# A change to a kernel

A Trainium2 kernel in raw Bass for eight cores. Each change is traced through the code before it is run; then its result is given, and at the end why.

## The inputs

From the reference program:

~~~python
kernel_name = 'mk_recurrent_d1_jaxref_1024_29ab9c'
~~~

The reference program's inputs, by name, type and shape, before any split over the cores:

~~~text
L0_attn_x: float32 [8, 2048, 1024]
L0_attn_win_f: float32 [4096, 1024]
L0_attn_wconv_f: float32 [2048, 1, 4]
L0_attn_bconv_f: float32 [2048]
L0_attn_wx_f: float32 [96, 2048]
L0_attn_wdt_f: float32 [2048, 64]
L0_attn_bdt_f: float32 [2048]
L0_attn_Alog_f: float32 [2048, 16]
L0_attn_Dp_f: float32 [2048]
L0_attn_wout_f: float32 [1024, 2048]
L0_attn_win_b: float32 [4096, 1024]
L0_attn_wconv_b: float32 [2048, 1, 4]
L0_attn_bconv_b: float32 [2048]
L0_attn_wx_b: float32 [96, 2048]
L0_attn_wdt_b: float32 [2048, 64]
L0_attn_bdt_b: float32 [2048]
L0_attn_Alog_b: float32 [2048, 16]
L0_attn_Dp_b: float32 [2048]
L0_attn_wout_b: float32 [1024, 2048]
L0_attn_wproj: float32 [1024, 2048]
L0_attn_bproj: float32 [1024]
L0_ffn_W1: float32 [4096, 1024]
L0_ffn_b1: float32 [4096]
L0_ffn_W2: float32 [1024, 4096]
L0_ffn_b2: float32 [1024]
~~~

## The kernel

This version passes the check below. Parts that the changes do not touch are left out, as marked.

~~~python
import math
from collections import defaultdict
from contextlib import ExitStack
import numpy as np
import concourse.bass as bass
import concourse.mybir as mybir
from concourse.bass_utils import run_bass_kernel_spmd
F32 = mybir.dt.float32
BF16 = mybir.dt.bfloat16
AF = mybir.ActivationFunctionType
ALU = mybir.AluOpType
AX = mybir.AxisListType.X
P = 128
T, D, E, NS, RK, FF = 2048, 1024, 2048, 16, 64, 4096
TC = 512
NCH = T // TC
NET = E // P
NKD = D // P
NFT = FF // P
GN = 4
NG = NS // GN
NSTEP = 2 * NCH * NET
# ... lines 23 to 27 left out
NQ = 56
FARAWAY = 1e36
YB, MU, MC, MB = 4, 5, 6, 7
def info(s):
    j, et = divmod(s, NET)
# ... lines 33 to 40 left out
def carried(s):
    return s < NSTEP and info(s)[0] % NCH != 0
def carry_out(s):
    return info(s)[0] % NCH != NCH - 1
def fix_no(s):
# ... lines 46 to 51 stand in the diff
    return MC if s <= NSTEP - LEAD + 2 else MU
WSEQ = [("u", a) for a in range(NET)] + [("z", 0)]
for _s in range(NSTEP):
    WSEQ += [("u", a) for a in u_tiles(_s)]
    if _s + 1 < NSTEP:
        WSEQ.append(("z", _s + 1))
# ... lines 58 to 64 left out
    j, et, fwd, c, half = info(idx)
# ... lines 66 to 91 left out
        self.out_no = {}
        self.G = -1
# ... lines 94 to 328 left out
def build_program():
# ... lines 330 to 334 left out
    for s_ in "fb":
# ... lines 336 to 341 left out
        din(f"alog_{s_}", (P, NET * NS))
# ... lines 343 to 348 left out
    def scr(name, shape):
        return nc.dram_tensor(name, list(shape), BF16, kind="Internal").ap()
    winq = scr("winq", (2, 2 * NET, P, D))
    diagq = scr("diagq", (2 * NET, P, 640))
    bc_scr = scr("bc_scr", (4, NS * TC))
    y_scr = scr("y_scr", (2 * NET, P, T))
    wp_scr = scr("wp_scr", (NKD, P, 2 * NET, P))
# ... lines 356 to 362 stand in the diff
            return ctx.enter_context(nc.sbuf_tensor(name, [rows, cols], dt))
        def sem(name):
            return ctx.enter_context(nc.semaphore(name))
        def sems(name, k):
# ... lines 367 to 373 stand in the diff
        relu_done = sem("relu_done")
        consts_set, stats_done, normed, diag_done, a_done, cb2_done, du_done, diagB0_done, scanned, \
            c_done, gated, capped, total_done, product_done = (
                sem(n) for n in ("consts_set", "stats_done", "normed", "diag_done", "a_done",
                                 "cb2_done", "du_done", "diagB0_done", "scanned", "c_done", "gated",
                                 "capped", "total_done", "product_done"))
        far_set, b_done, pc_done, acar_done, carry_added, zeroed = (
            sem(n) for n in ("far_set", "b_done", "pc_done", "acar_done", "carry_added",
                             "zeroed"))
        ld_const, ld_alog, ld_id, ld_wx, ld_wdt = (
            sem(n) for n in ("ld_const", "ld_alog", "ld_id", "ld_wx", "ld_wdt"))
        ld_x = sems("ld_x", 10)
        st_diag = sems("st_diag", 12)
        ld_w0 = sems("ld_w0_", NET)
        ld_win, ld_winc, st_win = sems("ld_win", 3), sems("ld_winc", 3), sems("st_win", 3)
        st_cast = sems("st_cast", 8)
        ld_slab, ld_slabc = sems("ld_slab", 2), sems("ld_slabc", 2)
# ... lines 391 to 397 stand in the diff
        st_ev = sems("st_ev", 2)
        ld_gx, st_out = sems("ld_gx", 3), sems("st_out", 3)
        ld_half = st_diag[0:4]
        xn = sb("xn", NKD * T)
        Bsl = sb("Bsl", 5 * GN * TC)
        Csl = sb("Csl", 5 * GN * TC)
# ... lines 404 to 411 left out
        duT = sb("duT", 2 * TC)
        hb = sb("hb", 4 * GN * TC)
        hcar = sb("hcar", NET * NS, F32)
        acx = sb("acx", 2 * NS, F32)
        acar = sb("acar", 2 * NS)
# ... lines 417 to 427 left out
        ident = sb("ident", P)
# ... lines 429 to 437 left out
        ps = ctx.enter_context(nc.psum_tensor("ps", [P, 8 * TC], F32))
# ... lines 439 to 444 left out
        bT = gacc[:, 0:4 * NS]
        def bank(i):
            return ps[:, i * TC:(i + 1) * TC]
        def ring(t, n, k):
            return t[:, (n % k) * TC:(n % k + 1) * TC]
# ... lines 450 to 459 left out
        def win_sl(i):
            if i < 10:
                return Bsl[:, i * D:(i + 1) * D]
            if i < NET:
                return Csl[:, (i - 10) * D:(i - 9) * D]
# ... lines 465 to 468 left out
        def hb_sl(G):
            return hb[:, (G % 4) * 2048:(G % 4 + 1) * 2048]
        def hb_half(G, p_):
            return hb_sl(G)[:, p_ * 1024:(p_ + 1) * 1024]
        def ring5(t, q):
            return t[:, (q % 5) * 2048:(q % 5 + 1) * 2048]
        def diagB_sl(j, g):
# ... lines 476 to 486 stand in the diff
            return acar[:, s % 2 * NS:s % 2 * NS + NS]
# ... lines 488 to 496 left out
        def out_x(n):
            if n < 3 * NKD:
                return ring(xo, n, 3)
# ... lines 500 to 502 left out
            return xn[:, dm * T + 3 * TC:dm * T + 4 * TC]
# ... lines 504 to 515 stand in the diff
            uses[bk] += 1
            turn[what] = (bk, uses[bk])
# ... lines 518 to 523 left out
            bk, k = turn[what]
            e.wait_ge(free[bk], k)
# ... lines 526 to 536 stand in the diff
            w, m = divmod(i, 64)
            return 96 * w + (m + 1 if m < 32 else 32 + 2 * (m - 31))
        def tensor_program(pe):
            def project(kind, idx, bk):
# ... lines 541 to 549 left out
                for k in range(NKD):
                    mm = pe.matmul(out=bank(bk), lhsT=win_sl(i)[:, k * P:(k + 1) * P],
                                   rhs=xn_sl(k, c), start=(k == 0), stop=(k == NKD - 1))
                mm.then_inc(full[bk], 1)
            def turn_x(i, bk):
                pe.wait_ge(normed, i + 1)
                take(pe, bk, ("turn", i))
                pb = bank(bk).bitcast(BF16)
                for k in range(NKD):
                    tr = pe.transpose(out=pb[:, k * P:(k + 1) * P],
                                      in_=xnt(i)[:, k * P:(k + 1) * P], identity=ident[:])
                tr.then_inc(full[bk], 1)
            def convolve(a, bk):
# ... lines 563 to 572 left out
                for sft in range(4):
# ... lines 574 to 578 left out
                    mm = pe.matmul(out=o, lhsT=dg, rhs=i, start=(sft == 0),
                                   stop=(sft == 3 and not halo))
                    if halo and sft > 0:
# ... lines 582 to 586 left out
                        mm = pe.matmul(out=o, lhsT=dg, rhs=i, start=False, stop=(sft == 3))
                mm.then_inc(full[bk], 1)
            def dt_b_c(j, bk):
# ... lines 590 to 593 left out
                for et in range(NET):
                    mm = pe.matmul(out=bank(bk)[0:96, :], lhsT=wx[:, et * 96:(et + 1) * 96],
                                   rhs=ring(uring, j * NET + et, UR), start=(et == 0),
                                   stop=(et == NET - 1))
                mm.then_inc(full[bk], 1)
            def delta_in(s):
# ... lines 600 to 605 left out
                pe.matmul(out=bank(bk), lhsT=wdt[:, et * P:(et + 1) * P],
                          rhs=ring(dbc, j, 2)[0:RK, :], start=True, stop=True).then_inc(full[bk], 1)
            def times_b(G):
                s, g = divmod(G, NG)
                if s >= NSTEP:
                    return
                j, et = divmod(s, NET)
                cr = carried(s)
                if g == 0:
                    taken_out(pe, "duT", s)
                if et == 0:
                    if j == 0:
                        pe.wait_ge(diagB0_done, g + 1)
                    else:
                        pe.wait_ge(ld_D[g % 2], d_turn(j, g))
                if G >= 1:
                    pe.wait_ge(scanned, 2 * G - 1)
                else:
                    pe.wait_ge(free[0], uses[0])
                    pe.wait_ge(free[1], uses[1])
                if cr and g == 0:
                    pe.wait_ge(acar_done, fix_no(s) + 1)
                for k in range(4):
                    for n in range(2):
                        i = 2 * k + n
                        mm = pe.matmul(out=ps[:, n * TC + k * P:n * TC + (k + 1) * P],
                                       lhsT=ring(duT, s, 2)[:, k * P:(k + 1) * P],
                                       rhs=diagB_sl(j, g)[:, i * P:(i + 1) * P],
                                       start=(k == 0), stop=(k == 3 and not cr))
                if cr:
                    for n in range(2):
                        t0 = n * TC + first(s)
                        a0 = GN * g + n
# ... lines 639 to 644 stand in the diff
                pb = bank(MU).bitcast(BF16)
                for k in range(4):
                    tr = pe.transpose(out=pb[:, k * P:(k + 1) * P],
                                      in_=ring(du, s, 2)[:, k * P:(k + 1) * P], identity=ident[:])
                if j is not None:
                    taken_out(pe, "dbc", j)
                    for k in range(4):
                        tr = pe.transpose(out=pb[:, TC + k * 96:TC + (k + 1) * 96],
                                          in_=ring(dbc, j, 2)[0:96, k * P:(k + 1) * P],
                                          identity=ident[0:96, 0:96])
                tr.then_inc(full[MU], 1)
            def sum_states(G):
                s, g = divmod(G, NG)
                if g == 0:
                    pe.wait_ge(ld_dd[s % 2], 16 * (s // 2 + 1))
                    if s >= 1:
# ... lines 661 to 668 stand in the diff
                mm.then_inc(y_summed, 1)
            def units(s, g):
                for what, *v in plan.units[s, g]:
                    if what == "wp":
# ... lines 673 to 677 left out
                        for k in range(NKD):
                            o = k * TC + (et % 4) * P
                            q = h_ * 8192 + k * D + hf * TC
                            mm = pe.matmul(out=bank(MB), lhsT=slab_sl(i)[:, o:o + P],
                                           rhs=big[:, q:q + TC], start=(k == 0),
                                           stop=(k == NKD - 1))
                        mm.then_inc(full[MB], 1)
                    elif what == "ffn1":
# ... lines 686 to 689 left out
                        for k in range(NKD):
                            o = k * TC + (ft % 4) * P
                            mm = pe.matmul(out=bank(MB), lhsT=slab_sl(i)[:, o:o + P],
                                           rhs=xn_sl(k, c), start=(k == 0), stop=(k == NKD - 1))
                        mm.then_inc(full[MB], 1)
                    elif what == "ffn2":
# ... lines 696 to 701 left out
                        for ft in range(8 * part, 8 * part + 8):
                            mm = pe.matmul(out=bank(MB), lhsT=slab_sl(i)[:, ft * P:(ft + 1) * P],
                                           rhs=ring(big, ft, NFT), start=(ft == 0),
                                           stop=(ft == NFT - 1))
                        if part == 3:
                            mm.then_inc(full[MB], 1)
                    elif what == "out":
# ... lines 709 to 716 left out
                        for k in range(8 * part, 8 * part + 8):
                            mm = pe.matmul(out=bank(bk), lhsT=slab_sl(i)[:, k * P:(k + 1) * P],
                                           rhs=ring(big, k, 32), start=(k == 0), stop=(k == 31))
                        if part == 3:
                            mm.then_inc(full[bk], 1)
# ... lines 722 to 724 left out
                    elif what == "half":
# ... lines 726 to 730 left out
                        for k in range(8 * part, 8 * part + 8):
                            mm = pe.matmul(out=bank(MB), lhsT=half_sl(dm)[:, k * P:(k + 1) * P],
                                           rhs=ring(big, k, 32), start=(k == 0),
                                           stop=(k == NET - 1))
                        if part == 1:
                            mm.then_inc(full[MB], 1)
# ... lines 737 to 765 left out
            times_b(0)
            delta_in(1)
            for s in range(NSTEP):
# ... lines 769 to 777 left out
                times_b(G0 + 1)
                units(s, 0)
                if s >= 1:
                    sum_states(G0 - 1)
                if s + 2 < NSTEP:
# ... lines 783 to 788 stand in the diff
                for a, bk in zip(us, (MU, MB)):
                    project("u", a, bk)
# ... lines 791 to 795 left out
                times_b(G0 + 3)
# ... lines 797 to 804 left out
                times_b(G0 + 4)
# ... lines 806 to 809 left out
            for dm in range(NKD):
# ... lines 811 to 815 left out
                if dm == 2:
                    pe.wait_ge(scanned, 2 * NSTEP * NG)
                take(pe, bk, ("last", dm))
                for k in range(NET):
# ... lines 820 to 824 left out
                    mm = pe.matmul(out=bank(bk), lhsT=half_sl(m)[:, k * P:(k + 1) * P], rhs=r,
                                   start=(k == 0), stop=(k == NET - 1))
                mm.then_inc(full[bk], 1)
# ... lines 828 to 832 left out
        def scalar_program(act):
            def rstd(c):
                act.wait_ge(stats_done, 8 * c + 8 + c)
                r = lnst[:, 96 + 4 * c:100 + 4 * c]
                act.activation(out=r, in_=mv[:, 8 * c + 1:8 * c + 8:2], func=AF.Ln,
                               bias=cst[:, 0:1]).then_inc(rstd_done, 1)
                act.wait_ge(rstd_done, 2 * c + 1)
                act.activation(out=r, in_=r, func=AF.Exp, scale=-0.5).then_inc(rstd_done, 1)
            def put_x(i):
                bk = turn["turn", i][0]
                complete(act, "turn", i)
                act.activation(out=xn[:].rearrange("p (k t) -> p k t", k=NKD)
                               [:, :, i * P:(i + 1) * P],
                               in_=bank(bk).bitcast(BF16).rearrange("p (k t) -> p k t", k=NKD),
                               func=AF.Copy).then_inc(free[bk], 1)
            def put_u(a):
# ... lines 849 to 853 left out
                op = act.activation(out=ring(uraw, a, 2), in_=bank(bk), func=AF.Copy)
                if j % NCH != NCH - 1:
                    src = bank(bk)[:, TC - 3:TC] if fwd else bank(bk)[:, 0:3]
                    op = act.activation(out=tail_sl(j, et), in_=src, func=AF.Copy)
                op.then_inc(free[bk], 1)
            def silu_u(a):
# ... lines 860 to 862 left out
                if a >= UR:
                    act.wait_ge(dskipped, a - UR + 1)
                    act.wait_ge(du_done, a - UR + 1)
                act.activation(out=ring(uring, a, UR), in_=bank(bk), func=AF.Silu,
                               bias=cb[:, half * 32 + et:half * 32 + et + 1]).then_inc(free[bk], 1)
            def silu_z(s):
# ... lines 869 to 872 left out
                act.activation(out=ring(zb, s, 2), in_=bank(bk), func=AF.Silu) \
                    .then_inc(free[bk], 1)
            def put_dbc(j):
                bk = turn["dbc", j][0]
                complete(act, "dbc", j)
                if j >= 1:
                    complete(act, "delta", j * NET - 1 - NET if j > 1 else 0)
# ... lines 880 to 893 stand in the diff
                                   in_=pb[:, TC:TC + 4 * 96].rearrange("p (k n) -> p k n", k=4)
                                   [:, :, RK:RK + NS], func=AF.Copy).then_inc(bT_done, 1)
                act.activation(out=ring(duT, s, 2), in_=pb[:, 0:TC], func=AF.Copy).then_inc(free[MU], 1)
            def delta_exp(s):
# ... lines 898 to 900 left out
                if s >= 1:
                    act.wait_ge(delta_done, s)
                if 2 <= s < NQ + 2:
                    act.activation(out=spe[:], in_=bank(bk), func=AF.Exp,
# ... lines 905 to 909 left out
                act.activation(out=bank(bk), in_=bank(bk), func=AF.Relu, scale=-1.0,
                               bias=cb2[:, half * NET + et:half * NET + et + 1]) \
                    .then_inc(relu_done, 1)
                act.wait_ge(relu_done, s + 1 if s < 2 else s - NQ + 1)
                act.activation(out=spe[:], in_=bank(bk), func=AF.Exp, scale=-1.0,
                               bias=cst[:, 3:4]).then_inc(free[bk], 1)
            def delta_ln(s):
                if 2 <= s < NQ + 2:
                    act.wait_ge(capped, s - 1)
# ... lines 919 to 922 left out
                if carried(s):
                    t0 = first(s)
                    act.activation(out=dt0[:, s % 3:s % 3 + 1], in_=spe[:, t0:t0 + 1],
                                   func=AF.Ln, bias=1.0).then_inc(dt0_done, 1)
                act.activation(out=ring(delta, s, 3), in_=spe[:], func=AF.Ln, bias=1.0) \
                    .then_inc(delta_done, 1)
            def carry_factor(s):
                j, et, fwd, c, half = info(s)
                k = fix_no(s)
                act.wait_ge(dt0_done, k + 1)
                if k >= 2:
                    act.wait_ge(acar_done, k - 1)
                act.activation(out=acx_sl(s), in_=A_sb[:, half * 256 + et * NS:
                                                       half * 256 + (et + 1) * NS],
                               func=AF.Exp, scale=dt0[:, s % 3:s % 3 + 1]).then_inc(acx_done, 1)
            def decay(G, p_):
                s, g = divmod(G, NG)
                if s >= NSTEP:
                    return
                j, et, fwd, c, half = info(s)
# ... lines 943 to 965 stand in the diff
                    complete(act, *unit)
                    if what in ("wp", "ffn2"):
# ... lines 968 to 970 left out
                    if what == "wp":
                        op = act.activation(out=ring(ev, n, 2), in_=bank(MB), func=AF.Copy)
                    elif what == "ffn1":
                        c, ft = v
                        op = act.activation(out=ring(big, ft, NFT), in_=bank(MB), func=AF.Relu,
                                            bias=bcols[:, ft:ft + 1])
                    elif what == "ffn2":
                        c, dm = v
                        op = act.activation(out=ring(ev, n, 2), in_=bank(MB), func=AF.Silu,
                                            bias=bcols[:, NFT + dm:NFT + dm + 1])
                    else:
                        dm = v[0]
                        op = act.activation(out=part_sl(dm), in_=bank(MB), func=AF.Identity,
                                            bias=bcols[:, NFT + NKD + dm:NFT + NKD + dm + 1])
                    op.then_inc(free[MB], 1)
            def sweep(s, slot):
                for what, *v in plan.sweep[s, slot]:
                    if what == "abs":
# ... lines 989 to 991 left out
                        act.activation(out=q_sl(i), in_=q_sl(i), func=AF.Abs,
                                       accum_out=gacc[:, 32 * w + m:32 * w + m + 1]) \
                            .then_inc(swept, 1)
                    elif what == "scale":
# ... lines 996 to 1000 left out
                        act.activation(out=q_sl(i), in_=q_sl(i), func=AF.Identity,
                                       scale=gacc[:, 68 + w:69 + w], bias=cst[:, 1:2]) \
                            .then_inc(swept, 1)
                    elif what == "sign":
                        m = v[0]
                        i = m // 32 * 64 + 32 + m % 32
                        act.wait_ge(swept, swept_by(i) - 1)
                        if m >= 2:
                            act.wait_ge(st_q[m % 2], 16 * (m // 2))
                        act.activation(out=qout[:, (i % 2) * D:(i % 2 + 1) * D], in_=q_sl(i),
                                       func=AF.Sign, bias=cst[:, 2:3]).then_inc(swept, 1)
# ... lines 1012 to 1025 left out
            act.activation(out=A_sb[:], in_=A_sb[:], func=AF.Exp).then_inc(a_exp, 1)
# ... lines 1027 to 1044 left out
            decay(0, 0)
            decay(1, 0)
# ... lines 1047 to 1049 left out
            for s in range(NSTEP):
# ... lines 1051 to 1055 left out
                decay(G0, 1)
# ... lines 1057 to 1064 left out
                if s in (1, 2):
                    rstd(s + 1)
                    for i in range(4 * s + 4, 4 * s + 8):
# ... lines 1068 to 1079 stand in the diff
                decay(G0 + 2, 1)
                evac(s, "1b")
# ... lines 1082 to 1085 left out
                if s + 2 < NSTEP:
                    delta_ln(s + 2)
                    if carried(s + 2):
                        carry_factor(s + 2)
                sweep(s, "2")
                decay(G0 + 4, 0)
                keep_carry(G0 + 2)
                decay(G0 + 3, 1)
                evac(s, "2")
                if jd is not None and jd < 2 * NCH - 1:
# ... lines 1096 to 1101 stand in the diff
                for i in range(4 * c, 4 * c + 4):
                    dve.wait_ge(ld_x[i % 10], 16 * (i // 10 + 1))
# ... lines 1104 to 1113 left out
                dve.wait_ge(rstd_done, 2 * c + 2)
# ... lines 1115 to 1125 left out
            def diag(i):
# ... lines 1127 to 1130 left out
                dve.tensor_mul(out=diag_sl(i).rearrange("p (k t) -> p k t", k=5),
                               in0=ident[:].unsqueeze(1).broadcast_to([P, 5, P]),
                               in1=cw[:, i * 5:(i + 1) * 5].unsqueeze(2)
                               .broadcast_to([P, 5, P])).then_inc(diag_done, 1)
            def diag_b0(g):
                complete(dve, "u", 2 * g + 1)
                dve.tensor_mul(
                    out=diagB_sl(0, g).rearrange("p (k n t) -> p k n t", k=4, n=2),
                    in0=ident[:].unsqueeze(1).unsqueeze(1).broadcast_to([P, 4, 2, P]),
                    in1=bT.rearrange("p (k n) -> p k n", k=4)[:, :, GN * g:GN * g + 2]
                    .unsqueeze(3).broadcast_to([P, 4, 2, P])).then_inc(diagB0_done, 1)
            def delta_u(s):
                dve.wait_ge(delta_done, s + 1)
                taken_out(dve, "conv", s)
                dve.tensor_mul(out=ring(du, s, 2), in0=ring(delta, s, 3), in1=ring(uring, s, UR)) \
                    .then_inc(du_done, 1)
            def scan(G, p_):
                s, g = divmod(G, NG)
                h = hb_half(G, p_)
                a = ps[:, p_ * 1024:(p_ + 1) * 1024]
# ... lines 1151 to 1171 stand in the diff
                if s % NET == 0:
                    dve.wait_ge(ld_C[q % 5], 16 * (q // 5 + 1))
                dve.tensor_mul(out=hb_half(G, 1), in0=hb_half(G, 1),
                               in1=ring5(Csl, q)[:, 1024:2048]).then_inc(c_done, 1)
            def gate(s):
                dve.wait_ge(y_summed, NG * s + NG)
# ... lines 1178 to 1180 left out
                dve.tensor_mul(out=ring(yb, s, 2), in0=bank(YB), in1=ring(zb, s, 2)) \
                    .then_inc(gated, 1)
            def cap(s):
                taken_out(dve, "delta", s)
                dve.tensor_scalar(out=spe[:], in0=spe[:], scalar1=math.exp(SPCAP), scalar2=None,
                                  op0=ALU.min).then_inc(capped, 1)
            def out_add(n, bk):
# ... lines 1188 to 1192 left out
                dve.tensor_add(out=out_x(n), in0=bank(bk).bitcast(BF16)[:, 0:TC], in1=out_x(n)) \
                    .then_inc(free[bk], 1)
            def units(s, g):
                for what, *v in plan.units[s, g]:
                    if what == "tail":
# ... lines 1198 to 1202 left out
                        dve.scalar_tensor_tensor(
                            out=ring(pst, n, 3), in0=bank(bk),
                            scalar=bcols[:, NFT + NKD + dm:NFT + NKD + dm + 1],
                            in1=ring(gst, n, 3), op0=ALU.add, op1=ALU.mult).then_inc(free[bk], 1)
# ... lines 1207 to 1209 left out
            def total(s, slot):
                for what, *v in plan.sweep[s, slot]:
                    if what == "total":
                        w = v[0]
                        dve.wait_ge(swept, swept_by(64 * w + 31))
# ... lines 1215 to 1235 left out
            dve.wait_ge(a_exp, 1)
# ... lines 1237 to 1256 left out
            dve.wait_ge(bT_done, 1)
# ... lines 1258 to 1296 left out
            for dm in range(NKD):
# ... lines 1298 to 1305 left out
                dve.tensor_mul(out=ring(pst, n, 3), in0=part_sl(dm), in1=last_g(dm)) \
# ... lines 1307 to 1310 left out
        def gpsimd_program(pool):
# ... lines 1312 to 1334 left out
            def far(s):
                t0 = first(s)
                pool.wait_ge(du_done, s + 1)
# ... lines 1338 to 1344 stand in the diff
                if g == 0:
                    pool.wait_ge(du_done, s + 1)
                if s % NET == 0:
                    pool.wait_ge(ld_B[q % 5], 16 * (q // 5 + 1))
                if G >= 4:
                    pool.wait_ge(y_summed, G - 3)
                pool.tensor_mul(out=hb_half(G, 1).rearrange("p (n t) -> p n t", n=2),
                                in0=ring(du, s, 2).unsqueeze(1).broadcast_to([P, 2, TC]),
                                in1=bcast_sl(j, g).rearrange("p (n t) -> p n t", n=2)) \
                    .then_inc(b_done, 1)
                if carried(s):
                    t0 = 2 * TC + first(s)
                    o = hb_sl(G)[:, t0:t0 + TC + 1:TC]
# ... lines 1358 to 1364 stand in the diff
                s, g = divmod(G, NG)
# ... lines 1366 to 1378 stand in the diff
                pool.tensor_mul(out=acar_sl(s), in0=acx_sl(s),
                                in1=hcar[:, et * NS:(et + 1) * NS]).then_inc(acar_done, 1)
# ... lines 1381 to 1383 left out
            pool.dma_start(out=ident[:], in_=dr["identity"]).then_inc(ld_id, 16)
            cast_slab(0)
            cast_slab(1)
            pool.memset(ring5(Csl, 4), 0.0).then_inc(zeroed, 1)
# ... lines 1388 to 1396 left out
            times_b(0)
            times_b(1)
            for s in range(NSTEP):
# ... lines 1400 to 1409 left out
                times_c(G0 - 1)
                times_b(G0 + 2)
                drip(G0 + 1)
                if more:
                    far(s + 1)
# ... lines 1415 to 1427 stand in the diff
                    complete(pool, "dbc", NCH - 1)
                    pool.dma_start(out=wx[:].rearrange("p (k m) -> p k m", k=NET),
# ... lines 1430 to 1433 left out
            times_c(NSTEP * NG - 1)
        def sync_program(sp):
# ... lines 1436 to 1461 left out
            def load_diagc(a):
                if NET <= a < NSTEP:
# ... lines 1464 to 1467 left out
                    sp.dma_start(out=ring(diagc, a, 2), in_=diagq[i][:, 0:512]) \
                        .then_inc(ld_dc[a % 2], 16)
            def load_diagd(s):
                if s < NSTEP:
# ... lines 1472 to 1474 left out
                    if s >= 2:
                        sp.wait_ge(dskipped, s - 1)
                    sp.dma_start(out=diagd[:, (s % 2) * P:(s % 2 + 1) * P],
                                 in_=diagq[i][:, 512:640]).then_inc(ld_dd[s % 2], 16)
# ... lines 1479 to 1485 stand in the diff
                                        g * 2048 + 1024:(g + 1) * 2048]
                             .unsqueeze(1).broadcast_to([1, P, 1024])).then_inc(ld_B[q % 5], 16)
            def load_d(j, g):
                q = j * NG + g
                if q >= 5:
                    sp.wait_ge(b_product,
                               (j if g else j - 1) * NET * NG - NG + (g - 1) % NG + 1)
# ... lines 1493 to 1507 stand in the diff
                             .unsqueeze(1).broadcast_to([1, P, 2048])).then_inc(ld_C[q % 5], 16)
            def spread_bc(j):
                o = (j % 2) * TC
                taken_out(sp, "dbc", j)
                if j >= 2:
                    for q in range((j - 2) * NG, (j - 1) * NG):
                        sp.wait_ge(ld_B[q % 5], 16 * (q // 5 + 1))
                        sp.wait_ge(ld_C[q % 5], 16 * (q // 5 + 1))
                sp.dma_start(out=bc_scr[2 * (j % 2):2 * (j % 2) + 1, :],
                             in_=dbc[RK:RK + NS, o:o + TC]).then_inc(st_bc[j % 2], 16)
                sp.dma_start(out=bc_scr[2 * (j % 2) + 1:2 * (j % 2) + 2, :],
                             in_=dbc[RK + NS:RK + 2 * NS, o:o + TC]).then_inc(st_bc[j % 2], 16)
                load_c(j, 0)
# ... lines 1521 to 1532 stand in the diff
                sp.dma_start(out=y_scr[half * NET + et][:, c * TC:(c + 1) * TC],
                             in_=ring(yb, s, 2)).then_inc(st_y[s % 2], 16)
# ... lines 1535 to 1546 left out
            def load_half(m):
# ... lines 1548 to 1550 left out
                elif m < 12:
# ... lines 1552 to 1589 left out
            def evac(s, slot):
                for unit in plan.evac[s, slot]:
# ... lines 1592 to 1601 left out
                    else:
                        _, c, dm = unit
                        sp.dma_start(out=g_scr[c, dm], in_=ring(ev, n, 2)).then_inc(st_ev[n % 2], 16)
            def units(s, g):
                for what, *v in plan.units[s, g]:
                    if what == "load":
# ... lines 1608 to 1612 left out
                        sp.dma_start(out=ring(gst, n, 3), in_=g_scr[c, dm]).then_inc(ld_gx[n % 3], 16)
# ... lines 1614 to 1629 left out
            def sweep(s, slot):
                for what, *v in plan.sweep[s, slot]:
                    if what == "load":
# ... lines 1633 to 1644 left out
                        if Q_PREV[i] is not None:
                            sp.wait_ge(swept, swept_by(Q_PREV[i]))
                        sp.dma_start(out=dst, in_=src).then_inc(ld_q[q_place(i)], 16)
                    elif what == "sign":
# ... lines 1649 to 1652 left out
                        sp.wait_ge(swept, swept_by(i))
# ... lines 1654 to 1679 left out
            for g in range(NG):
                load_b(0, g)
# ... lines 1682 to 1689 left out
            for s in range(NSTEP):
                G0 = s * NG
                j = s // NET
                us = u_tiles(s)
                jd = coming(s, 13)
# ... lines 1695 to 1701 stand in the diff
                group(G0)
                evac(s, "silu")
                evac(s, "0")
                if last_et:
                    load_b(j + 1, 2)
                    load_d(j + 1, 1)
                    store_dg(j + 1, 3, 0)
# ... lines 1709 to 1711 left out
                if soon:
                    load_b(j + 1, 0)
# ... lines 1714 to 1721 stand in the diff
                sweep(s, "1")
                units(s, 1)
                if last_et:
                    store_dg(j + 1, 3, 1)
# ... lines 1726 to 1730 left out
                    load_slab("u", a)
                if jd == 2 * NCH - 1:
# ... lines 1733 to 1747 stand in the diff
                group(G0 + 3)
                if jd is not None and jd < 2 * NCH - 1:
# ... lines 1750 to 1754 left out
                sweep(s, "3b")
                if jd is not None:
                    store_dg(jd, 0, 0)
                if soon:
                    store_dg(j + 1, 2, 1)
                if last_et:
                    load_d(j + 1, 3)
                    load_c(j + 1, 2)
                    load_c(j + 1, 3)
                sweep(s, "fill")
# ... lines 1765 to 1831 left out
~~~

## The check

Each version is built for the chip and then run in the instruction-level simulator with its race detector on. The run must end, and the outputs must be finite and agree with the reference within bounds. A version can fail by a data race, a semaphore race, a deadlock, NaN or inf, wrong values, a read of memory that it has not written, or a refusal by the build. The simulator fills memory that was never written with NaN and refuses most reads of bytes that still belong to an earlier tile.

## Change 1, to the kernel above

~~~diff
--- before.py
+++ after.py
@@ -46,6 +46,24 @@
     return s - NET if s < NCH * NET else s - 2 * NET
 def out_no(s):
     return s if s < (NCH - 1) * NET else s - NET
+PE_GROUPS = (1,)
+PE_CHUNKS = range(1, 6)
+def whole(G):
+    s, g = divmod(G, NG)
+    return 0 <= s < NSTEP and g in PE_GROUPS and s // NET in PE_CHUNKS
+WHOLE_TO = [0]
+SPLIT_CARRY_TO = [0]
+KEPT_EARLY_TO = [0]
+for _G in range(NSTEP * NG):
+    WHOLE_TO.append(WHOLE_TO[-1] + whole(_G))
+    KEPT_EARLY_TO.append(KEPT_EARLY_TO[-1] + (carry_out(_G // NG) and whole(_G)))
+    SPLIT_CARRY_TO.append(SPLIT_CARRY_TO[-1] + (carried(_G // NG) and not whole(_G)))
+def whole_no(G):
+    return WHOLE_TO[G + 1]
+def split_no(G):
+    return G + 1 - WHOLE_TO[G + 1]
+def pc_no(G):
+    return G + 1 + WHOLE_TO[G + 1]
 def first(s):
     return 0 if info(s)[2] else TC - 1
 def delta_bank(s):
@@ -356,7 +374,7 @@
     w1q = scr("w1q", (NKD, P, NKD, TC))
     w2q = scr("w2q", (NKD, P, NFT, P))
     g_scr = scr("g_scr", (NCH, NKD, P, TC))
-    dg_scr = scr("dg_scr", (NG, P * 1025))
+    dg_scr = scr("dg_scr", (NG + len(PE_GROUPS), P * 1025))
     plan = Plan()
     with ExitStack() as ctx:
         def sb(name, cols, dt=BF16, rows=P):
@@ -367,7 +385,8 @@
             return [sem(f"{name}{i}") for i in range(k)]
         full, free = (
             [sem(f"{n}{i}") if i != YB else None for i in range(8)] for n in ("full", "free"))
-        dskipped, y_summed, b_product = (sem(n) for n in ("dskipped", "y_summed", "b_product"))
+        dskipped, y_summed, b_product, b_second = (
+            sem(n) for n in ("dskipped", "y_summed", "b_product", "b_second"))
         exp_hb, exp_ps, delta_done, dt0_done, acx_done, carry_a, bT_done, swept, rstd_done, \
             a_exp = (sem(n) for n in ("exp_hb", "exp_ps", "delta_done", "dt0_done", "acx_done",
                                       "carry_a", "bT_done", "swept", "rstd_done", "a_exp"))
@@ -391,7 +410,7 @@
         ld_big, ld_bigc = sems("ld_big", 2), sems("ld_bigc", 2)
         ld_dc, ld_dd = sems("ld_dc", 2), sems("ld_dd", 2)
         st_bc = sems("st_bc", 2)
-        st_zero, st_dg = sem("st_zero"), sems("st_dg", NG)
+        st_zero, st_dg = sem("st_zero"), sems("st_dg", NG + len(PE_GROUPS))
         ld_B, ld_D, ld_C = sems("ld_B", 5), sems("ld_D", 2), sems("ld_C", 5)
         st_y = sems("st_y", 2)
         ld_q, st_q = sems("ld_q", 3), sems("st_q", 2)
@@ -476,11 +495,13 @@
             return ring5(Bsl, j * NG + g)[:, 0:1024]
         def bcast_sl(j, g):
             return ring5(Bsl, j * NG + g)[:, 1024:2048]
-        def dg_tile(g):
-            return dg_scr[g, 0:P * 1024].rearrange("(p c) -> p c", p=P)
+        def dg_no(g, p_):
+            return NG + PE_GROUPS.index(g) if p_ else g
+        def dg_tile(g, p_):
+            return dg_scr[dg_no(g, p_), 0:P * 1024].rearrange("(p c) -> p c", p=P)
         def dg_diag(g, n):
-            return dg_scr[g].rearrange("(t c) -> t c", c=1025)[:, 0:1024] \
-                .rearrange("t (k m c) -> m k t c", k=4, m=2)[n, :, :, 0]
+            return dg_scr[dg_no(g, n // 2)].rearrange("(t c) -> t c", c=1025)[:, 0:1024] \
+                .rearrange("t (k m c) -> m k t c", k=4, m=2)[n % 2, :, :, 0]
         def acx_sl(s):
             return acx[:, s % 2 * NS:s % 2 * NS + NS]
         def acar_sl(s):
@@ -504,12 +525,13 @@
         def x_view(c, dm):
             return dr["x"][c * TC:(c + 1) * TC, dm * P:(dm + 1) * P] \
                 .rearrange("(q p) f -> p q f", p=P)
-        def h_last(G):
+        def h_last(G, n0, n1):
             o = TC - 1 if info(G // NG)[2] else 0
-            return hb_sl(G)[:, o:o + (GN - 1) * TC + 1:TC]
-        def h_keep(G):
+            return hb_sl(G)[:, o + n0 * TC:o + (n1 - 1) * TC + 1:TC]
+        def h_keep(G, n0, n1):
             s, g = divmod(G, NG)
-            return hcar[:, s % NET * NS + g * GN:s % NET * NS + (g + 1) * GN]
+            o = s % NET * NS + g * GN
+            return hcar[:, o + n0:o + n1]
         turn = {}
         uses = [0] * 8
         def take(pe, bk, what):
@@ -526,11 +548,10 @@
         def d_turn(j, g):
             return 16 * (2 * (j - 1) + g // 2 + 1)
         def carry_no(G):
-            s, g = divmod(G, NG)
-            return NG * fix_no(s) + g + 1
+            return SPLIT_CARRY_TO[G + 1]
         def keep_no(G):
             s, g = divmod(G, NG)
-            return NG * out_no(s) + g + 1
+            return NG * out_no(s) + g + 1 + KEPT_EARLY_TO[G + 1]
         def x_turn(k):
             return 16 * len(range(k, 16, 10))
         def swept_by(i):
@@ -639,6 +660,30 @@
                         mm = pe.matmul(out=ps[:, t0:t0 + 1], lhsT=ident[:],
                                        rhs=acar_sl(s)[:, a0:a0 + 1], start=False, stop=True)
                 mm.then_inc(b_product, 1)
+            def times_b_second(G):
+                if not whole(G):
+                    return
+                s, g = divmod(G, NG)
+                j, et = divmod(s, NET)
+                q = j * NG + g
+                cr = carried(s)
+                if et == 0:
+                    pe.wait_ge(ld_B[q % 5], 16 * (q // 5 + 1))
+                pe.wait_ge(scanned, 2 * G)
+                for k in range(4):
+                    for n in range(2):
+                        i = 2 * k + n
+                        mm = pe.matmul(out=ps[:, (2 + n) * TC + k * P:(2 + n) * TC + (k + 1) * P],
+                                       lhsT=ring(duT, s, 2)[:, k * P:(k + 1) * P],
+                                       rhs=bcast_sl(j, g)[:, i * P:(i + 1) * P],
+                                       start=(k == 0), stop=(k == 3 and not cr))
+                if cr:
+                    for n in range(2):
+                        t0 = (2 + n) * TC + first(s)
+                        a0 = GN * g + 2 + n
+                        mm = pe.matmul(out=ps[:, t0:t0 + 1], lhsT=ident[:],
+                                       rhs=acar_sl(s)[:, a0:a0 + 1], start=False, stop=True)
+                mm.then_inc(b_second, 1)
             def turn_du(s, j):
                 pe.wait_ge(du_done, s + 1)
                 take(pe, MU, ("duT", s))
@@ -661,8 +706,8 @@
                         pe.wait_ge(gated, s)
                     pe.matmul(out=bank(YB), lhsT=diagd[:, (s % 2) * P:(s % 2 + 1) * P],
                               rhs=ring(uring, s, UR), start=True, stop=False).then_inc(dskipped, 1)
-                pe.wait_ge(pc_done, G + 1)
-                pe.wait_ge(c_done, G + 1)
+                pe.wait_ge(pc_done, pc_no(G))
+                pe.wait_ge(c_done, split_no(G))
                 for n in range(GN):
                     mm = pe.matmul(out=bank(YB), lhsT=ident[:], rhs=ring(hb_sl(G), n, GN),
                                    start=False, stop=(g == NG - 1 and n == GN - 1))
@@ -783,6 +828,7 @@
                     delta_in(s + 2)
                 if more:
                     turn_du(s + 1, None)
+                times_b_second(G0 + 1)
                 times_b(G0 + 2)
                 total(s, "1")
                 units(s, 1)
@@ -880,14 +926,16 @@
                 if j >= 2:
                     act.wait_ge(st_bc[j % 2], 32 * (j // 2))
                 if j >= 3:
-                    for g in range(NG):
-                        act.wait_ge(st_dg[g], 32 * (j - 2))
+                    for d_ in range(len(st_dg)):
+                        act.wait_ge(st_dg[d_], 32 * (j - 2))
                 act.activation(out=ring(dbc, j, 2)[0:96, :], in_=bank(bk)[0:96, :],
                                func=AF.Copy).then_inc(free[bk], 1)
             def put_du(s, j):
                 complete(act, "duT", s)
                 if s >= 2:
                     act.wait_ge(b_product, NG * (s - 1))
+                    if whole_no(NG * (s - 1) - 1):
+                        act.wait_ge(b_second, whole_no(NG * (s - 1) - 1))
                 pb = bank(MU).bitcast(BF16)
                 if j is not None:
                     act.activation(out=bT.rearrange("p (k n) -> p k n", k=4),
@@ -943,23 +991,33 @@
                 if g == 0 and p_ == 0:
                     act.wait_ge(delta_done, s + 1)
                     act.wait_ge(far_set, s + 1)
-                if p_ == 0 and G >= 4:
+                in_hb = p_ == 0 or whole(G)
+                if in_hb and G >= 4:
                     act.wait_ge(y_summed, G - 3)
-                if p_ == 1 and G >= 1:
+                elif in_hb:
+                    pass
+                elif p_ == 1 and G >= 1:
                     act.wait_ge(scanned, 2 * G)
                 elif p_ == 1:
                     act.wait_ge(free[2], uses[2])
                     act.wait_ge(free[3], uses[3])
                 for n in (2 * p_, 2 * p_ + 1):
                     col = half * 256 + et * NS + g * GN + n
-                    act.activation(out=bank(n) if p_ else ring(hb_sl(G), n, GN),
+                    act.activation(out=ring(hb_sl(G), n, GN) if in_hb else bank(n),
                                    in_=ring(delta, s, 3), func=AF.Exp,
                                    scale=A_sb[:, col:col + 1]) \
-                        .then_inc(exp_ps if p_ else exp_hb, 1)
+                        .then_inc(exp_hb if in_hb else exp_ps, 1)
             def keep_carry(G):
                 if G >= 0 and carry_out(G // NG):
+                    n0 = 2 if whole(G) else 0
                     act.wait_ge(scanned, 2 * G + 2)
-                    act.activation(out=h_keep(G), in_=h_last(G), func=AF.Copy).then_inc(carry_a, 1)
+                    act.activation(out=h_keep(G, n0, GN), in_=h_last(G, n0, GN), func=AF.Copy) \
+                        .then_inc(carry_a, 1)
+            def keep_first(G):
+                if whole(G) and carry_out(G // NG):
+                    act.wait_ge(scanned, 2 * G + 1)
+                    act.activation(out=h_keep(G, 0, 2), in_=h_last(G, 0, 2), func=AF.Copy) \
+                        .then_inc(carry_a, 1)
             def evac(s, slot):
                 for unit in plan.evac[s, slot]:
                     what, *v = unit
@@ -1068,12 +1126,14 @@
                         put_x(i)
                 decay(G0 + 2, 0)
                 keep_carry(G0)
-                decay(G0 + 1, 1)
+                if not whole(G0 + 1):
+                    decay(G0 + 1, 1)
                 evac(s, "1")
                 if s + 2 < NSTEP:
                     delta_exp(s + 2)
                 if more:
                     put_du(s + 1, None)
+                keep_first(G0 + 1)
                 sweep(s, "1")
                 decay(G0 + 3, 0)
                 keep_carry(G0 + 1)
@@ -1096,6 +1156,8 @@
                     put_dbc(jd)
                 sweep(s, "3")
                 decay(G0 + 5, 0)
+                if whole(G0 + 5):
+                    decay(G0 + 5, 1)
                 sweep(s, "3b")
         def vector_program(dve):
             def stats(c):
@@ -1151,21 +1213,28 @@
                 if not info(s)[2]:
                     h, a = h[:, ::-1], a[:, ::-1]
                 if p_ == 0:
-                    dve.wait_ge(exp_hb, 2 * G + 2)
+                    dve.wait_ge(exp_hb, 2 * (G + 1 + whole_no(G - 1)))
                     dve.wait_ge(b_product, G + 1)
                     d0, d1 = h, a
                 else:
-                    dve.wait_ge(exp_ps, 2 * G + 2)
-                    if carried(s):
-                        dve.wait_ge(carry_added, carry_no(G))
+                    if whole(G):
+                        dve.wait_ge(exp_hb, 2 * (G + 1 + whole_no(G)))
+                        dve.wait_ge(b_second, whole_no(G))
+                        d0, d1 = h, a
                     else:
-                        dve.wait_ge(b_done, G + 1)
-                    d0, d1 = a, h
+                        dve.wait_ge(exp_ps, 2 * split_no(G))
+                        if carried(s):
+                            dve.wait_ge(carry_added, carry_no(G))
+                        else:
+                            dve.wait_ge(b_done, split_no(G))
+                        d0, d1 = a, h
                 dve.tensor_tensor_scan(out=h, data0=d0, data1=d1, initial=0.0, op0=ALU.mult,
                                        op1=ALU.add).then_inc(scanned, 1)
             def times_c(G):
                 s, g = divmod(G, NG)
                 q = s // NET * NG + g
+                if whole(G):
+                    return
                 if carry_out(s):
                     dve.wait_ge(carry_a, keep_no(G))
                 dve.wait_ge(scanned, 2 * G + 2)
@@ -1338,7 +1407,7 @@
                 pool.memset(ring(delta, s, 3)[:, t0:t0 + 1], FARAWAY).then_inc(far_set, 1)
             def times_b(G):
                 s, g = divmod(G, NG)
-                if s >= NSTEP:
+                if s >= NSTEP or whole(G):
                     return
                 j = s // NET
                 q = j * NG + g
@@ -1358,7 +1427,7 @@
                     a0 = GN * g + 2
                     if g == 0:
                         pool.wait_ge(acar_done, fix_no(s) + 1)
-                    pool.wait_ge(b_done, G + 1)
+                    pool.wait_ge(b_done, split_no(G))
                     pool.tensor_add(out=o, in0=o, in1=acar_sl(s)[:, a0:a0 + 2]) \
                         .then_inc(carry_added, 1)
             def times_c(G):
@@ -1366,13 +1435,25 @@
                 q = s // NET * NG + g
                 if G < 0:
                     return
-                pool.wait_ge(c_done, G + 1)
+                pool.wait_ge(c_done, split_no(G))
+                if whole(G):
+                    pool.wait_ge(scanned, 2 * G + 1)
                 if carry_out(s):
-                    pool.wait_ge(carry_a, keep_no(G))
+                    pool.wait_ge(carry_a, keep_no(G) - whole(G))
                 if s % NET == 0:
                     pool.wait_ge(ld_C[q % 5], 16 * (q // 5 + 1))
                 pool.tensor_mul(out=hb_half(G, 0), in0=hb_half(G, 0),
                                 in1=ring5(Csl, q)[:, 0:1024]).then_inc(pc_done, 1)
+            def times_c_second(G):
+                s, g = divmod(G, NG)
+                q = s // NET * NG + g
+                if s < NQ:
+                    pool.wait_ge(capped, s + 1)
+                pool.wait_ge(scanned, 2 * G + 2)
+                if carry_out(s):
+                    pool.wait_ge(carry_a, keep_no(G))
+                pool.tensor_mul(out=hb_half(G, 1), in0=hb_half(G, 1),
+                                in1=ring5(Csl, q)[:, 1024:2048]).then_inc(pc_done, 1)
             def carry_in(s):
                 et = s % NET
                 pool.wait_ge(acx_done, fix_no(s) + 1)
@@ -1415,13 +1496,22 @@
                     if carried(s + 1):
                         carry_in(s + 1)
                 times_c(G0)
-                times_b(G0 + 3)
+                if whole(G0 + 1):
+                    times_c(G0 + 1)
+                else:
+                    times_b(G0 + 3)
                 casts(s, "1")
                 drip(G0 + 2)
-                times_c(G0 + 1)
-                times_b(G0 + 4)
+                if whole(G0 + 1):
+                    times_c_second(G0 + 1)
+                    times_b(G0 + 3)
+                else:
+                    times_c(G0 + 1)
+                    times_b(G0 + 4)
                 drip(G0 + 3)
                 times_c(G0 + 2)
+                if whole(G0 + 1):
+                    times_b(G0 + 4)
                 times_b(G0 + 5)
                 casts(s, "3")
                 if s == NCH * NET - LEAD:
@@ -1479,7 +1569,15 @@
             def load_b(j, g):
                 q = j * NG + g
                 if q >= 5:
-                    sp.wait_ge(b_done, (j if g else j - 1) * NET * NG - NG + (g - 1) % NG + 1)
+                    G = (j if g else j - 1) * NET * NG - NG + (g - 1) % NG
+                    if whole(G):
+                        sp.wait_ge(b_second, whole_no(G))
+                    else:
+                        sp.wait_ge(b_done, split_no(G))
+                if whole(j * NET * NG + g):
+                    sp.wait_ge(st_dg[dg_no(g, 1)], 32 * j)
+                    sp.dma_start(out=bcast_sl(j, g), in_=dg_tile(g, 1)).then_inc(ld_B[q % 5], 16)
+                    return
                 sp.wait_ge(st_bc[j % 2], 32 * (j // 2 + 1))
                 sp.dma_start(out=bcast_sl(j, g),
                              in_=bc_scr[2 * (j % 2):2 * (j % 2) + 1,
@@ -1493,15 +1591,15 @@
                 sp.wait_ge(st_dg[g], 32 * j)
                 if d_turn(j, g) > 16:
                     sp.wait_ge(ld_D[g % 2], d_turn(j, g) - 16)
-                sp.dma_start(out=diagB_sl(j, g), in_=dg_tile(g)).then_inc(ld_D[g % 2], 16)
+                sp.dma_start(out=diagB_sl(j, g), in_=dg_tile(g, 0)).then_inc(ld_D[g % 2], 16)
             def load_c(j, g):
                 q = j * NG + g
                 if q == 4:
-                    sp.wait_ge(st_zero, 16 * NG)
+                    sp.wait_ge(st_zero, 16 * len(st_dg))
                 if q >= 5:
                     G = (j if g else j - 1) * NET * NG - NG + (g - 1) % NG
-                    sp.wait_ge(c_done, G + 1)
-                    sp.wait_ge(pc_done, G + 1)
+                    sp.wait_ge(c_done, split_no(G))
+                    sp.wait_ge(pc_done, pc_no(G))
                 sp.wait_ge(st_bc[j % 2], 32 * (j // 2 + 1))
                 sp.dma_start(out=ring5(Csl, q),
                              in_=bc_scr[2 * (j % 2) + 1:2 * (j % 2) + 2, g * 2048:(g + 1) * 2048]
@@ -1521,12 +1619,15 @@
             def store_dg(j, g, n):
                 o = (j % 2) * TC
                 if j == 1:
-                    sp.wait_ge(st_zero, 16 * NG)
+                    sp.wait_ge(st_zero, 16 * len(st_dg))
+                elif n < 2:
+                    sp.wait_ge(ld_D[g % 2], d_turn(j - 1, g))
                 else:
-                    sp.wait_ge(ld_D[g % 2], d_turn(j - 1, g))
+                    q = (j - 1) * NG + g
+                    sp.wait_ge(ld_B[q % 5], 16 * (q // 5 + 1))
                 n0 = RK + GN * g + n
                 sp.dma_start(out=dg_diag(g, n), in_=dbc[n0:n0 + 1, o:o + TC],
-                             allow_slow_non_contiguous=True).then_inc(st_dg[g], 16)
+                             allow_slow_non_contiguous=True).then_inc(st_dg[dg_no(g, n // 2)], 16)
             def store_y(s):
                 j, et, fwd, c, half = info(s)
                 sp.wait_ge(gated, s + 1)
@@ -1695,7 +1796,8 @@
                 soon = coming(s, 14) is not None
                 last_et = s % NET == NET - 1 and j + 1 < 2 * NCH
                 if last_et:
-                    load_b(j + 1, 1)
+                    if not whole(G0 + NG + 1):
+                        load_b(j + 1, 1)
                     load_d(j + 1, 0)
                 if soon:
                     store_dg(j + 1, 0, 1)
@@ -1714,8 +1816,8 @@
                     store_dg(j + 1, 1, 0)
                 if s == 3:
                     sp.wait_ge(zeroed, 1)
-                    for g in range(NG):
-                        sp.dma_start(out=dg_tile(g), in_=ring5(Csl, 4)[:, 0:1024]) \
+                    for g, p_ in [(g, 0) for g in range(NG)] + [(g, 1) for g in PE_GROUPS]:
+                        sp.dma_start(out=dg_tile(g, p_), in_=ring5(Csl, 4)[:, 0:1024]) \
                             .then_inc(st_zero, 16)
                 group(G0 + 1)
                 evac(s, "1")
@@ -1733,15 +1835,21 @@
                     spread_bc(jd)
                 if soon:
                     store_dg(j + 1, 1, 1)
+                    if whole(G0 + 2 * NG + 1):
+                        store_dg(j + 1, 1, 2)
                 group(G0 + 2)
                 units(s, 2)
                 load_diagd(s + 2)
                 if last_et:
+                    if whole(G0 + NG + 1):
+                        load_b(j + 1, 1)
                     load_b(j + 1, 3)
                     load_c(j + 1, 1)
                 evac(s, "2")
                 sweep(s, "2")
                 if soon:
+                    if whole(G0 + 2 * NG + 1):
+                        store_dg(j + 1, 1, 3)
                     store_dg(j + 1, 2, 0)
                 if s + 1 < NSTEP:
                     load_slab("z", s + 1)
~~~

### Trace

1. The diff in order.
- Index helpers: `whole(G)` holds for g = 1 and j = 1..5. Prefix counts feed `whole_no`, `split_no` and `pc_no`.
- `dg_scr` and `st_dg` grow from 4 to 5; `b_second` is new.
- `dg_no`, `dg_tile`, `dg_diag`, `h_last` and `h_keep` take a half or a column range; `carry_no` and `keep_no` are recounted.
- PE: `times_b_second` writes PSUM banks 2 and 3; the `sum_states` waits are recounted.
- ACT: `put_dbc` and `put_du` waits; `decay` may write hb for p_ = 1; `keep_first` is new.
- DVE: `scan` operands and waits; `times_c` returns for whole groups.
- Pool: `times_b` skips whole groups; `times_c` waits change; `times_c_second` and a reordered main loop are new.
- SP: `load_b`, `load_c`, `load_d`, `store_dg`, the zeroing loop, a moved `load_b(j + 1, 1)` and new stores.

2. exp_hb and exp_ps counts. The first whole group is G=65 (s=16). ACT issues `decay(G0 + 5, 0)` and then `decay(G0 + 5, 1)` at the end of s=15, both onto exp_hb. `scan(65,0)` waits 2*(66+0)=132: groups 0..65 give 132. `scan(65,1)` waits 2*(66+1)=134, the next two. `scan(66,0)` waits 2*(67+1)=136, and `decay(66,0)` follows in s=16. On exp_ps, G=66 waits 2*66=132, where 65 is omitted. Both sequences agree. At the far end `whole(513)` is false, since s would be 128.

3. Can ACT overwrite a live hb slot? The second half was formerly written by Pool after `y_summed, G - 3`. The new branch `if in_hb and G >= 4` waits for the same value, so group G-4 is summed first. The g=0 waits on delta_done and far_set for that step precede on the same ACT queue, in `decay(G0 + 4, 0)`. The slot is free and its delta is ready.

4. PSUM banks 2 and 3. `scan(64,1)` reads them as decay; `times_b_second(65)` waits `scanned, 2 * G` = 130, which is that scan's increment. `scan(65,1)` reads them after `b_second` = 1. `decay(66,1)` waits scanned 132, after that scan. Hence PE, DVE and ACT never share the banks at once. Flags: k=0 starts each bank, k=1..3 write columns with cleared bits, and the carry column adds at a set bit; the Trainium skill on PSUM describes precisely this overwrite-then-add. The operands are bf16 [128,128], legal, with output slices inside one bank.

5. Meaning of the scan. For whole groups `d0, d1 = h, a`: decay in hb, du*B in PSUM, as the p_=0 half uses. The reversed direction flips both, and `first(s)` places the carry at TC-1. Columns a0 = GN*g+2+n match states 2 and 3. `acar` readiness comes from the wait in `times_b` at g=0, earlier on the PE queue.

6. duT and acar reuse. `put_du(s)` waits b_product for steps through s-2 and also `b_second, whole_no(NG*(s-1)-1)`. For acar, Pool's `carry_in(s + 1)` follows `times_c(G0 - 1)`, whose c_done implies scans, which imply b_product of G0-1, issued after the `b_second` matmuls; TensorE matmuls complete in program order by the Trainium skill. Covered.

7. carry_a. ACT's order is `keep_carry(G0)`, `keep_first(G0+1)`, `keep_carry(G0+1)`. For G=64, keep_no = 4*16+0+1+0=65; for 65, 66+1=67, with the early half at 66. Pool waits `keep_no(G) - whole(G)` = 66, then 67 in the second half. At j=4, s=64, out_no is 48 and the early count is 32 from j=1,2; j=3 keeps nothing and adds nothing. Consistent. carry_added counts only split carried groups, matching Pool's skip.

8. pc_done, c_done and b_done. Pool order in a whole step: `times_c(G0)`, `times_c(G0+1)`, `times_c_second(G0+1)`, `times_c(G0+2)`. pc_no(64)=65, pc_no(65)=67, pc_no(66)=68: in sequence. `times_c(65)` has c_done only for group 64, but the added wait `scanned, 2 * G + 1` covers its own first half. `times_c_second` waits 2G+2. b_done uses split_no in `scan`, `load_b` and the carry add alike.

9. Does `capped, s + 1` reach its value? Caps run for steps 2..57, giving at most 56; s<56 needs at most 56. `cap(s+2)` needs `delta_exp(s+2)`, which ACT issues before `keep_first`. The printed dependencies give no cycle; the DVE loop order is left out.

10. DRAM tiles. Five tiles are zeroed, so `16 * len(st_dg)` = 80. `store_dg` n=2,3 goes to index 4 with n%2; the last diagonal offset is 127*1025+7*128=131071, inside P*1025. Each j adds 32 to st_dg[4], so `load_b` waits 32*j. The next store waits for ld_B of q=(j-1)*4+1. `put_dbc` at j=7 waits 160, and stores for j=1..5 total 160. The guard `whole(G0 + 2 * NG + 1)` fits a step with et=14, as the name `soon` implies; `coming` is left out.

11. bcast slots. PE waits ld_B at et=0 in Pool's place. `load_b(j+1,2)` overwrites the slot of group 1 and now waits `b_second` of the current step's G0+1. Does SP block something PE needs first? PE needs scan(G0,1), `units(s,0)`, `delta_in(s+2)` and `turn_du(s+1)`; SP has already issued `group(G0)` and `evac` "0". SP's following `load_d(j+1,1)` waits only b_product. The visible loads later in SP's step feed later slots. No cycle appears.

12. Could PE stall DVE? `times_b_second` follows `turn_du(s + 1)`, needing du_done s+2, so `delta_u(s+1)` must precede `scan(G0+1,1)` on DVE. Formerly the printed lines forced it only before `scan(G0+2,0)`. If DVE issues it in between, a cycle forms. Those lines are omitted, so this stays open. Pool's `far(s + 1)` waits for the same du_done before `times_c(G0)`, which suits an early issue without proving it.

13. Weighing. The counts, slots, banks and DRAM tiles all agree on first, middle and last trips. The riskiest new access is the PE write of banks 2 and 3, closed by `pe.wait_ge(scanned, 2 * G)` with `b_second`. The remaining exposure is a deadlock through the unseen DVE order. The forecast is a pass, with deadlock as the main alternative.

Verdict before the run: it passes the check (chance of passing: 76 in 100).

### Result

The version passed the check. It also gave the right result on a Trainium2 chip.

## Why change 1 passed

A near version failed with a data race:

~~~text
PsumBankConflict: PSUM bank conflict (core 0): DVE READ(ps) and the earlier Activation WRITE(ps) both use PSUM bank 2, partitions 0-31, and nothing orders them: the earlier instruction is Activation instruction #630 and engine DVE is only synchronized with Activation instructions through #629.
Prior Instruction I-20830 : ACT Activation out=[dt.float32@ps_set+1024:[[4096, 128], [1, 512]]] in=[dt.bfloat16@delta_set+512:[[1536, 128], [1, 512]], 0, dt.float32@A_sb_set+2:[[512, 128], [1, 1]], 0] func=ActivationFunctionType.Exp  update:S[exp_1]++1
[cut]
~~~

From that version to this one (the hunks that bear on the fault; 4 others are left out):

~~~diff
--- before.py
+++ after.py
@@ -388,6 +388,6 @@
         dskipped, y_summed, b_product, b_second = (
             sem(n) for n in ("dskipped", "y_summed", "b_product", "b_second"))
-        exp_0, exp_1, delta_done, dt0_done, acx_done, carry_a, bT_done, swept, rstd_done, \
-            a_exp = (sem(n) for n in ("exp_0", "exp_1", "delta_done", "dt0_done", "acx_done",
+        exp_hb, exp_ps, delta_done, dt0_done, acx_done, carry_a, bT_done, swept, rstd_done, \
+            a_exp = (sem(n) for n in ("exp_hb", "exp_ps", "delta_done", "dt0_done", "acx_done",
                                       "carry_a", "bT_done", "swept", "rstd_done", "a_exp"))
         relu_done = sem("relu_done")
@@ -1007,5 +1007,5 @@
                                    in_=ring(delta, s, 3), func=AF.Exp,
                                    scale=A_sb[:, col:col + 1]) \
-                        .then_inc(exp_1 if p_ else exp_0, 1)
+                        .then_inc(exp_hb if in_hb else exp_ps, 1)
             def keep_carry(G):
                 if G >= 0 and carry_out(G // NG):
@@ -1214,13 +1214,14 @@
                     h, a = h[:, ::-1], a[:, ::-1]
                 if p_ == 0:
-                    dve.wait_ge(exp_0, 2 * G + 2)
+                    dve.wait_ge(exp_hb, 2 * (G + 1 + whole_no(G - 1)))
                     dve.wait_ge(b_product, G + 1)
                     d0, d1 = h, a
                 else:
-                    dve.wait_ge(exp_1, 2 * G + 2)
                     if whole(G):
+                        dve.wait_ge(exp_hb, 2 * (G + 1 + whole_no(G)))
                         dve.wait_ge(b_second, whole_no(G))
                         d0, d1 = h, a
                     else:
+                        dve.wait_ge(exp_ps, 2 * split_no(G))
                         if carried(s):
                             dve.wait_ge(carry_added, carry_no(G))
~~~

The near version broke in the decay count. For a whole group, ACT issues `decay(G0 + 5, 1)` at the end of the previous step, ahead of the next step's `decay(G0, 1)`. Around G=65 the p_=1 order is therefore 63, 65, 64.

The near version counted by p_ (`exp_1 if p_ else exp_0`), and `scan(64, 1)` waited for exp_1 at 2*64+2 = 130. Groups 0 to 63 give 128, and group 65's two early increments make 130. The wait could pass before group 64's decay had written banks 2 and 3.

The message fits G=64: the ACT write goes to `ps_set+1024` (bank 2, n=2), from `delta_set+512` (16 % 3 = 1), with `A_sb_set+2` (et=0, g=0, n=2). The DVE reader is likely `scan(64, 1)`; its instruction is not printed.

Here `exp_hb if in_hb else exp_ps` counts by destination. exp_ps receives 64's pair after 63's, so `2 * split_no(G)` = 130 means group 64. exp_hb receives 65's first pair at 132 and its second at 134, which the scans await. The rule, from code and message: where other increments could fill its count, a counting wait names an event only if increments arrive in the counted order. The kernel before the change counted p_=1 in group order, which protected it.

The trace in hindsight. Step 2 decided it: its 132, 134, 136 on exp_hb and 132 on exp_ps recount correctly. It did not state that group 65's second half is issued before group 64's, which is the hazard, and step 13 named the bank 2 and 3 write as riskiest instead.

Step 11 is false in "waits only b_product": `load_d` also waits `st_dg[g]` at `32 * j`, and `ld_D` when `d_turn(j, g) > 16`.

Steps 9, 10 and 12 leaned on left-out lines (the DVE loop, `coming`). The pass settles step 12's doubt in the simulator: no cycle formed there. The stated chip result was also right.

To carry over. When a change issues one group's work ahead of an earlier group's on a queue that shares a counting semaphore, list the increments in issue order and check that each wait's count is reached by the intended group.
